# Folding the residual and LayerNorm centring into the output matmul, with the x transposes moved ahead of the edge batches

A Trainium2 kernel in raw Bass, reviewed for correctness before it was run.

## The reference

~~~python
import numpy as np
import jax
import jax.numpy as jnp
def _softmax(x, axis=-1):
    return jax.nn.softmax(x, axis=axis)
def _gelu(x):
    return jax.nn.gelu(x, approximate=True)
def _silu(x):
    return jax.nn.silu(x)
def _sigmoid(x):
    return jax.nn.sigmoid(x)
def _layernorm(x, axis=-1, eps=1e-05):
    m = jnp.mean(x, axis=axis, keepdims=True)
    v = jnp.var(x, axis=axis, keepdims=True)
    return (x - m) / jnp.sqrt(v + eps)
def _scatter_add(tgt, idx, src, axis=0):
    return tgt.at[idx].add(src)
def _segment_sum(src, seg, n):
    return jax.ops.segment_sum(src, seg, n)
kernel_name = 'mk_gnn_resnorm_d1_gnn_r8_849a8b'
def setup_inputs(seed: int=0):
    np.random.seed(seed)
    _w = jnp.asarray
    def _rec_inputs():
        import jax
        import jax.numpy as jnp
        _gk = jax.random.key(seed)
        x = -0.0005121 + 1.001 * jax.random.normal(jax.random.fold_in(_gk, 1), (12500, 32), jnp.float32)
        src = jax.random.randint(jax.random.fold_in(_gk, 2), (400000,), 0, 12500, jnp.int32)
        dst = jax.random.randint(jax.random.fold_in(_gk, 3), (400000,), 0, 12500, jnp.int32)
        _o = jnp.argsort(dst, stable=True)
        src = src[_o]
        dst = dst[_o]
        edge_attr_32 = -9.77346e-05 + 0.999888 * jax.random.normal(jax.random.fold_in(_gk, 12), (400000, 32), jnp.float32)
        return (x, src, dst, edge_attr_32)
    x, src, dst, edge_attr_32 = _rec_inputs()
    def _L0_gnn_setup():
        import jax, jax.numpy as jnp
        import numpy as np
        N_NODES = 12500
        N_EDGES = 200000
        D = 32
        key = jax.random.key(seed)
        k1, k2, k3, k4, k5 = jax.random.split(key, 5)
        node_inputs = jax.random.normal(k1, (N_NODES, D), dtype=jnp.float32)
        edge_inputs = jax.random.normal(k2, (N_EDGES, D), dtype=jnp.float32)
        src = jax.random.randint(k3, (N_EDGES,), 0, N_NODES, dtype=jnp.int32)
        dst = jax.random.randint(k4, (N_EDGES,), 0, N_NODES, dtype=jnp.int32)
        lim = 1.0 / np.sqrt(D)
        W = jax.random.uniform(k5, (D, D), minval=-lim, maxval=lim, dtype=jnp.float32)
        b = jnp.zeros((D,), dtype=jnp.float32)
        eps = jnp.zeros((1,), dtype=jnp.float32)
        return {'node_inputs': node_inputs, 'edge_inputs': edge_inputs, 'src': src, 'dst': dst, 'W': W, 'b': b, 'eps': eps}
    _L0_gnn_all = _L0_gnn_setup()
    _L0_gnn_in = {k: v for k, v in _L0_gnn_all.items() if k in ('W', 'b', 'eps')}
    del _L0_gnn_all
    return {'x': x, 'src': src, 'dst': dst, 'edge_attr_32': edge_attr_32, 'L0_gnn_W': _L0_gnn_in['W'], 'L0_gnn_b': _L0_gnn_in['b'], 'L0_gnn_eps': _L0_gnn_in['eps']}
def reference(x, src, dst, edge_attr_32, L0_gnn_W, L0_gnn_b, L0_gnn_eps):
    import jax
    import jax.numpy as jnp
    def _L0_gnn_ref(node_inputs, edge_inputs, src, dst, W, b, eps):
        import jax, jax.numpy as jnp
        import numpy as np
        N_NODES = 12500
        N_EDGES = 200000
        D = 32
        msg = jax.nn.relu(node_inputs[src] + edge_inputs)
        agg = jax.ops.segment_sum(msg, dst, num_segments=N_NODES)
        h = (1.0 + eps[0]) * node_inputs + agg
        return h @ W.T + b
    x = _layernorm(x + _L0_gnn_ref(x, edge_attr_32, src, dst, L0_gnn_W, L0_gnn_b, L0_gnn_eps), axis=-1)
    return x
_drawn_inputs = setup_inputs
def setup_inputs(seed=0):
    import zlib
    import numpy as np
    out = dict(_drawn_inputs(seed))
    spreads = {'L0_gnn_b': (0.0, 0.708)}
    factors = {}
    for name, (base, spread) in spreads.items():
        noise = np.random.default_rng([zlib.crc32(name.encode()), seed]).standard_normal(out[name].shape)
        drawn = base * np.exp(spread * noise) if base else spread * noise
        out[name] = jnp.asarray(drawn.astype(out[name].dtype))
    for name, factor in factors.items():
        out[name] = (out[name] * factor).astype(out[name].dtype)
    return out
~~~

## The kernel before

This version passed the check below.

~~~python
import concourse.bass as bass
from concourse import mybir
from contextlib import ExitStack
P = 128
def gnn_kernel(nc, x, src, dst, edge, weight, bias, eps, out):
    F32, I32 = mybir.dt.float32, mybir.dt.int32
    ALU, ACT, AX = mybir.AluOpType, mybir.ActivationFunctionType, mybir.AxisListType
    NODES, D = x.shape
    EDGES = src.shape[0]
    TILES = 25
    BATCH = P * TILES
    BATCHES = EDGES // BATCH
    RING = 4
    PEEL = RING + (BATCHES - RING) % RING
    ROUNDS = (BATCHES - PEEL) // RING
    WINDOW = 192
    WINDOWS = -(-NODES // WINDOW)
    ROW = TILES * D
    NP = 125
    NT = NODES // NP
    TGROUP = 4
    OGROUP = 10
    OGROUPS = NT // OGROUP
    LN_EPS = 1e-5
    assert EDGES == BATCH * BATCHES and NODES == NP * NT and PEEL + ROUNDS * RING == BATCHES
    assert NT % TGROUP == 0 and NT % OGROUP == 0 and BATCHES <= P
    src_v = src.rearrange("(b p j) -> b p j", p=P, j=TILES)
    dst_v = dst.rearrange("(b p j) -> p b j", p=P, j=TILES)
    dst_rows = dst.rearrange("(b e) -> b e", e=BATCH)
    edge_v = edge.rearrange("(b p j) f -> b p (j f)", p=P, j=TILES)
    x_v = x.rearrange("(p t) f -> p t f", t=NT)
    out_v = out.rearrange("(p t) f -> p t f", t=NT)
    base_dram = nc.dram_tensor("base_dram", [1, BATCHES], F32, kind="Internal").ap()
    ctx = ExitStack()
    with ctx:
        def sb(name, shape, dt=F32):
            return ctx.enter_context(nc.sbuf_tensor(name, shape, dt))
        def ps(name, shape):
            return ctx.enter_context(nc.psum_tensor(name, shape, F32))
        def sem(name):
            return ctx.enter_context(nc.semaphore(name))
        index = [sb(f"index{s}", [P, TILES], I32) for s in range(RING)]
        rows = [sb(f"rows{s}", [P, ROW]) for s in range(RING)]
        msg = [sb(f"msg{s}", [P, ROW]) for s in range(RING)]
        onehot = [sb(f"onehot{s}", [P, TILES, WINDOW]) for s in range(2)]
        win = [ps(f"win{s}", [P, 512]) for s in range(2)]
        aggT = sb("aggT", [D + 1, WINDOWS * WINDOW + WINDOW])
        x_sb = sb("x_sb", [NP, NT, D])
        rel = sb("rel", [P, BATCHES, TILES])
        base_all = sb("base_all", [P, BATCHES])
        base_row = sb("base_row", [1, BATCHES], I32)
        span_row = sb("span_row", [1, BATCHES])
        span_max = sb("span_max", [1, 1], I32)
        dst_sb = sb("dst_sb", [P, BATCHES, TILES], I32)
        dst_b = sb("dst_b", [BATCHES, BATCH], I32)
        dmin = sb("dmin", [BATCHES, 1])
        dmax = sb("dmax", [BATCHES, 1])
        base_i = sb("base_i", [BATCHES, 1], I32)
        span = sb("span", [BATCHES, 1])
        iota_sb = sb("iota_sb", [P, WINDOW], I32)
        lane_i = sb("lane_i", [P, 1], I32)
        lane = sb("lane", [P, 1])
        ident = sb("ident", [P, P])
        eps_sb = sb("eps_sb", [D, 1])
        scale = sb("scale", [D, 1])
        w_sb = sb("w_sb", [D, D])
        wb = sb("wb", [D + 1, D])
        far = sb("far", [P, TILES])
        lneps = sb("lneps", [NP, 1])
        iota = ps("iota", [P, 512])
        xT = [ps(f"xT{s}", [P, 512]) for s in range(2)]
        z = [ps(f"z{s}", [P, 512]) for s in range(2)]
        mean = sb("mean", [NP, NT])
        var = sb("var", [NP, NT])
        rstd = sb("rstd", [NP, NT])
        sq = [sb(f"sq{s}", [NP, OGROUP, D]) for s in range(2)]
        index_loaded = [sem(f"index_loaded{s}") for s in range(RING)]
        edges_loaded = [sem(f"edges_loaded{s}") for s in range(RING)]
        rows_gathered = [sem(f"rows_gathered{s}") for s in range(RING)]
        sums_ready = sem("sums_ready")
        msgs_ready = sem("msgs_ready")
        onehot_ready = sem("onehot_ready")
        win_ready = sem("win_ready")
        win_added = sem("win_added")
        dst_loaded = sem("dst_loaded")
        x_loaded = sem("x_loaded")
        small_loaded = sem("small_loaded")
        bases_ready = sem("bases_ready")
        base_written = sem("base_written")
        base_rows_loaded = sem("base_rows_loaded")
        base_all_loaded = sem("base_all_loaded")
        iota_ready = sem("iota_ready")
        ident_ready = sem("ident_ready")
        setup_step = sem("setup_step")
        wT_ready = sem("wT_ready")
        wb_ready = sem("wb_ready")
        bias_loaded = sem("bias_loaded")
        xT_ready = sem("xT_ready")
        xT_used = sem("xT_used")
        scale_ready = sem("scale_ready")
        rel_ready = sem("rel_ready")
        span_ready = sem("span_ready")
        agg_ready = sem("agg_ready")
        z_ready = sem("z_ready")
        y_ready = sem("y_ready")
        ln_step = sem("ln_step")
        sq_ready = sem("sq_ready")
        var_ready = sem("var_ready")
        std_ready = sem("std_ready")
        out_ready = sem("out_ready")
        out_stored = sem("out_stored")
        far_loaded = sem("far_loaded")
        far_gathered = sem("far_gathered")
        far_sums = sem("far_sums")
        far_msgs = sem("far_msgs")
        far_step = sem("far_step")
        far_onehot = sem("far_onehot")
        far_win = sem("far_win")
        far_added = sem("far_added")
        block = ctx.enter_context(nc.Block())
        def batches(eng, step):
            for b in range(PEEL):
                step(b, b % RING, b // RING)
            with eng.Fori(0, ROUNDS) as i:
                for u in range(RING):
                    step(i * RING + (PEEL + u), (PEEL + u) % RING, i + (PEEL + u) // RING)
        def one(ap3, b):
            return ap3[bass.ds(b, 1), :, :].rearrange("o p f -> (o p) f")
        @block.sync
        def _(sp):
            sp.dma_start(index[0][:, :], src_v[0]).then_inc(index_loaded[0], 16)
            sp.dma_start(dst_b[:, :], dst_rows).then_inc(dst_loaded, 16)
            sp.dma_start(x_sb[:, :, :], x_v).then_inc(x_loaded, 16)
            sp.dma_start(w_sb[:, :], weight).then_inc(small_loaded, 16)
            sp.dma_start(eps_sb[:, :], eps.rearrange("(a b) -> a b", a=1).to_broadcast([D, 1])).then_inc(small_loaded, 16)
            sp.dma_start(wb[D:D + 1, :], bias.rearrange("(a f) -> a f", a=1)).then_inc(bias_loaded, 16)
            def load(b, slot, use):
                first = isinstance(use, int) and use == 0
                if not first:
                    sp.wait_ge(rows_gathered[slot], use * (16 * TILES))
                if not (first and slot == 0):
                    sp.dma_start(index[slot][:, :], one(src_v, b)).then_inc(index_loaded[slot], 16)
                if not first:
                    sp.wait_ge(win_ready, b - RING + 1)
                sp.dma_start(msg[slot][:, :], one(edge_v, b)).then_inc(edges_loaded[slot], 16)
            batches(sp, load)
            sp.wait_ge(span_ready, 1)
            reach = sp.value_load(span_max[0:1, 0:1], min_val=0, max_val=NODES)
            with sp.If(reach >= WINDOW):
                with sp.Fori(0, BATCHES) as b:
                    sp.wait_ge(far_added, b * WINDOWS + 1)
                    sp.dma_start(index[0][:, :], one(src_v, b)).then_inc(far_loaded, 16)
                    sp.dma_start(msg[0][:, :], one(edge_v, b)).then_inc(far_loaded, 16)
            for g in range(OGROUPS):
                t = slice(g * OGROUP, (g + 1) * OGROUP)
                sp.wait_ge(out_ready, g + 1)
                sp.dma_start(out_v[:, t, :], x_sb[:, t, :]).then_inc(out_stored, 16)
            sp.wait_ge(out_stored, 16 * OGROUPS)
        @block.gpsimd
        def _(pool):
            nc.gpsimd.iota(iota_sb[:, :], pattern=[[1, WINDOW]], base=0, channel_multiplier=0).then_inc(iota_ready, 1)
            nc.gpsimd.iota(lane_i[:, :], pattern=[[0, 1]], base=0, channel_multiplier=1).then_inc(iota_ready, 1)
            def gather_tiles(slot, done):
                for j in range(TILES):
                    pool.indirect_dma_start(
                        rows[slot][:, j * D:(j + 1) * D], None, x,
                        bass.IndirectOffsetOnAxis(index[slot][:, j:j + 1], 0)).then_inc(done, 16)
            def gather(b, slot, use):
                if not (isinstance(use, int) and use == 0):
                    pool.wait_ge(sums_ready, b - RING + 1)
                pool.wait_ge(index_loaded[slot], use * 16 + 16)
                gather_tiles(slot, rows_gathered[slot])
            batches(pool, gather)
            pool.wait_ge(span_ready, 1)
            reach = pool.value_load(span_max[0:1, 0:1], min_val=0, max_val=NODES)
            with pool.If(reach >= WINDOW):
                with pool.Fori(0, BATCHES) as b:
                    pool.wait_ge(far_loaded, b * 32 + 32)
                    gather_tiles(0, far_gathered)
        @block.vector
        def _(dve):
            steps = [0]
            def wait_own(ins):
                steps[0] += 1
                ins.then_inc(setup_step, 1)
                dve.wait_ge(setup_step, steps[0])
            dve.wait_ge(dst_loaded, 16)
            nc.vector.tensor_reduce(dmin[:, :], dst_b[:, :], AX.X, ALU.min)
            wait_own(nc.vector.tensor_reduce(dmax[:, :], dst_b[:, :], AX.X, ALU.max))
            nc.vector.tensor_copy(base_i[:, :], dmin[:, :])
            nc.vector.tensor_tensor(span[:, :], dmax[:, :], dmin[:, :], ALU.subtract).then_inc(bases_ready, 1)
            dve.wait_ge(iota_ready, 2)
            wait_own(nc.vector.tensor_copy(lane[:, :], lane_i[:, :]))
            nc.vector.tensor_copy(iota[:, 0:WINDOW], iota_sb[:, :])
            nc.vector.tensor_scalar(ident[:, :], iota_sb[:, 0:P], lane[:, 0:1], None, ALU.is_equal).then_inc(ident_ready, 1)
            nc.vector.memset(lneps[:, :], LN_EPS)
            nc.vector.memset(aggT[D:D + 1, :], 1.0)
            wait_own(nc.vector.memset(aggT[0:D, :], 0.0))
            dve.wait_ge(base_all_loaded, 32)
            nc.vector.tensor_tensor(rel[:, :, :], dst_sb[:, :, :],
                                    base_all[:, :].rearrange("p (b o) -> p b o", o=1).to_broadcast([P, BATCHES, TILES]),
                                    ALU.subtract).then_inc(rel_ready, 1)
            dve.wait_ge(base_rows_loaded, 32)
            nc.vector.tensor_reduce(span_max[0:1, 0:1], span_row[0:1, :], AX.X, ALU.max).then_inc(span_ready, 1)
            dve.wait_ge(small_loaded, 32)
            nc.vector.tensor_scalar(scale[:, :], eps_sb[:, :], 1.0, None, ALU.add).then_inc(scale_ready, 1)
            dve.wait_ge(wT_ready, 1)
            nc.vector.tensor_copy(wb[0:D, :], z[0][0:D, 0:D]).then_inc(wb_ready, 1)
            dve.wait_ge(rel_ready, 1)
            def mark(slot2, which):
                return nc.vector.tensor_tensor(
                    onehot[slot2][:, :, :],
                    iota[:, 0:WINDOW].rearrange("p (o w) -> p o w", o=1).to_broadcast([P, TILES, WINDOW]),
                    which.to_broadcast([P, TILES, WINDOW]), ALU.is_equal)
            def add_window(b, slot2):
                base = dve.value_load(base_row[0:1, bass.ds(b, 1)], min_val=0, max_val=NODES - 1)
                dve.wait_ge(win_ready, b + 1)
                if not (isinstance(b, int) and b == 0):
                    dve.wait_ge(win_added, b)
                at = aggT[0:D, bass.ds(base, WINDOW)]
                nc.vector.tensor_tensor(at, at, win[slot2][0:D, 0:WINDOW], ALU.add).then_inc(win_added, 1)
            def batch(b, slot, use):
                first = isinstance(use, int) and use == 0
                slot2 = slot % 2
                if not (first and slot < 2):
                    dve.wait_ge(win_ready, b - 1)
                which = rel[:, bass.ds(b, 1), :].rearrange("p o j -> p (o j)").rearrange("p (j o) -> p j o", o=1)
                mark(slot2, which).then_inc(onehot_ready, 1)
                dve.wait_ge(rows_gathered[slot], use * (16 * TILES) + 16 * TILES)
                dve.wait_ge(edges_loaded[slot], use * 16 + 16)
                nc.vector.tensor_tensor(msg[slot][:, :], rows[slot][:, :], msg[slot][:, :], ALU.add).then_inc(sums_ready, 1)
                if not (first and slot == 0):
                    add_window(b - 1, (slot - 1) % 2)
            dve.wait_ge(base_rows_loaded, 32)
            batches(dve, batch)
            add_window(BATCHES - 1, (BATCHES - 1) % 2)
            dve.wait_ge(span_ready, 1)
            reach = dve.value_load(span_max[0:1, 0:1], min_val=0, max_val=NODES)
            dve.wait_ge(win_added, BATCHES)
            with dve.If(reach >= WINDOW):
                nc.vector.memset(far[:, :], 0.0).then_inc(far_added, 1)
                with dve.Fori(0, BATCHES) as b:
                    relb = rel[:, bass.ds(b, 1), :].rearrange("p o j -> p (o j)")
                    dve.wait_ge(far_gathered, b * (16 * TILES) + 16 * TILES)
                    dve.wait_ge(far_loaded, b * 32 + 32)
                    nc.vector.tensor_tensor(msg[0][:, :], rows[0][:, :], msg[0][:, :], ALU.add).then_inc(far_sums, 1)
                    nc.vector.tensor_scalar(far[:, :], relb, base_all[:, bass.ds(b, 1)], 1.0, ALU.add, ALU.add).then_inc(far_step, 1)
                    dve.wait_ge(far_step, b * (WINDOWS + 3) + 1)
                    nc.vector.scalar_tensor_tensor(far[:, :], relb, float(WINDOW), far[:, :], ALU.is_ge, ALU.mult).then_inc(far_step, 1)
                    dve.wait_ge(far_step, b * (WINDOWS + 3) + 2)
                    nc.vector.tensor_scalar(far[:, :], far[:, :], 1.0, None, ALU.subtract).then_inc(far_step, 1)
                    with dve.Fori(0, WINDOWS) as w:
                        dve.wait_ge(far_step, b * (WINDOWS + 3) + w + 3)
                        mark(0, far[:, :].rearrange("p (j o) -> p j o", o=1)).then_inc(far_onehot, 1)
                        dve.wait_ge(far_onehot, b * WINDOWS + w + 1)
                        nc.vector.tensor_scalar(far[:, :], far[:, :], float(WINDOW), None, ALU.subtract).then_inc(far_step, 1)
                        dve.wait_ge(far_win, b * WINDOWS + w + 1)
                        at = aggT[0:D, bass.ds(w * WINDOW, WINDOW)]
                        nc.vector.tensor_tensor(at, at, win[0][0:D, 0:WINDOW], ALU.add).then_inc(far_added, 1)
            aggT_v = aggT[0:D, 0:NODES].rearrange("f (p t) -> f t p", t=NT)
            dve.wait_ge(scale_ready, 1)
            for g in range(NT // TGROUP):
                at = aggT_v[:, g * TGROUP:(g + 1) * TGROUP, :]
                dve.wait_ge(xT_ready, g + 1)
                nc.vector.scalar_tensor_tensor(at, xT[g % 2][0:D, 0:TGROUP * NP].rearrange("f (t p) -> f t p", p=NP),
                                               scale[:, 0:1], at, ALU.mult, ALU.add).then_inc(agg_ready, 1)
            ln = [0]
            def own(ins):
                ln[0] += 1
                ins.then_inc(ln_step, 1)
                dve.wait_ge(ln_step, ln[0])
            for g in range(OGROUPS):
                t = slice(g * OGROUP, (g + 1) * OGROUP)
                y = x_sb[:, t, :]
                def wide(v):
                    return v[:, t].rearrange("p (t o) -> p t o", o=1).to_broadcast([NP, OGROUP, D])
                dve.wait_ge(z_ready, g + 1)
                ins = nc.vector.tensor_tensor(y, z[g % 2][0:NP, 0:OGROUP * D].rearrange("p (t f) -> p t f", f=D), y, ALU.add)
                ins.then_inc(y_ready, 1)
                dve.wait_ge(y_ready, g + 1)
                own(nc.vector.tensor_reduce(mean[:, t], y, AX.X, ALU.add))
                own(nc.vector.tensor_scalar(mean[:, t], mean[:, t], 1.0 / D, None, ALU.mult))
                own(nc.vector.tensor_tensor(y, y, wide(mean), ALU.subtract))
                own(nc.vector.tensor_tensor(sq[g % 2][:, :, :], y, y, ALU.mult))
                nc.vector.tensor_reduce(var[:, t], sq[g % 2][:, :, :], AX.X, ALU.add).then_inc(var_ready, 1)
                dve.wait_ge(std_ready, g + 1)
                own(nc.vector.reciprocal(rstd[:, t], rstd[:, t]))
                nc.vector.tensor_tensor(y, y, wide(rstd), ALU.mult).then_inc(out_ready, 1)
        @block.scalar
        def _(act):
            act.dma_start(dst_sb[:, :, :], dst_v).then_inc(base_all_loaded, 16)
            act.wait_ge(bases_ready, 1)
            act.dma_start(base_dram.rearrange("o b -> b o"), dmin[:, :]).then_inc(base_written, 16)
            act.dma_start(base_row[0:1, :], base_i[:, :]).then_inc(base_rows_loaded, 16)
            act.dma_start(span_row[0:1, :], span[:, :]).then_inc(base_rows_loaded, 16)
            act.wait_ge(base_written, 16)
            act.dma_start(base_all[:, :], base_dram.to_broadcast([P, BATCHES])).then_inc(base_all_loaded, 16)
            def relu(b, slot, use):
                act.wait_ge(sums_ready, b + 1)
                nc.scalar.activation(msg[slot][:, :], msg[slot][:, :], ACT.Relu).then_inc(msgs_ready, 1)
            batches(act, relu)
            act.wait_ge(span_ready, 1)
            reach = act.value_load(span_max[0:1, 0:1], min_val=0, max_val=NODES)
            with act.If(reach >= WINDOW):
                with act.Fori(0, BATCHES) as b:
                    act.wait_ge(far_sums, b + 1)
                    nc.scalar.activation(msg[0][:, :], msg[0][:, :], ACT.Relu).then_inc(far_msgs, 1)
            for g in range(OGROUPS):
                t = slice(g * OGROUP, (g + 1) * OGROUP)
                act.wait_ge(var_ready, g + 1)
                nc.scalar.activation(rstd[:, t], var[:, t], ACT.Sqrt, bias=lneps[:, 0:1], scale=1.0 / D).then_inc(std_ready, 1)
        @block.tensor
        def _(pe):
            pe.wait_ge(ident_ready, 1)
            pe.wait_ge(small_loaded, 32)
            nc.tensor.transpose(z[0][0:D, 0:D], w_sb[:, :], ident[0:D, 0:D]).then_inc(wT_ready, 1)
            pe.wait_ge(x_loaded, 16)
            def transpose_group(g):
                for t in range(TGROUP):
                    last = nc.tensor.transpose(xT[g % 2][0:D, t * NP:(t + 1) * NP], x_sb[:, g * TGROUP + t, :], ident[0:NP, 0:NP])
                last.then_inc(xT_ready, 1)
            def sum_tiles(slot, slot2):
                for j in range(TILES):
                    last = nc.tensor.matmul(win[slot2][0:D, 0:WINDOW], msg[slot][:, j * D:(j + 1) * D],
                                            onehot[slot2][:, j, :], start=(j == 0), stop=(j == TILES - 1))
                return last
            def batch(b, slot, use):
                if not (isinstance(use, int) and use == 0 and slot < 2):
                    pe.wait_ge(win_added, b - 1)
                pe.wait_ge(onehot_ready, b + 1)
                pe.wait_ge(msgs_ready, b + 1)
                sum_tiles(slot, slot % 2).then_inc(win_ready, 1)
            batches(pe, batch)
            pe.wait_ge(span_ready, 1)
            reach = pe.value_load(span_max[0:1, 0:1], min_val=0, max_val=NODES)
            with pe.If(reach >= WINDOW):
                with pe.Fori(0, BATCHES) as b:
                    pe.wait_ge(far_msgs, b + 1)
                    with pe.Fori(0, WINDOWS) as w:
                        pe.wait_ge(far_added, b * WINDOWS + w + 1)
                        pe.wait_ge(far_onehot, b * WINDOWS + w + 1)
                        sum_tiles(0, 0).then_inc(far_win, 1)
            for g in range(NT // TGROUP):
                if g >= 2:
                    pe.wait_ge(agg_ready, g - 1)
                transpose_group(g)
            h_v = aggT[:, 0:NODES].rearrange("f (p t) -> f t p", t=NT)
            pe.wait_ge(wb_ready, 1)
            pe.wait_ge(bias_loaded, 16)
            pe.wait_ge(agg_ready, NT // TGROUP)
            for g in range(OGROUPS):
                if g >= 2:
                    pe.wait_ge(y_ready, g - 1)
                for t in range(OGROUP):
                    last = nc.tensor.matmul(z[g % 2][0:NP, t * D:(t + 1) * D], h_v[:, g * OGROUP + t, :], wb[:, :], start=True, stop=True)
                last.then_inc(z_ready, 1)
def kernel(x, src, dst, edge_attr_32, L0_gnn_W, L0_gnn_b, L0_gnn_eps):
    import numpy as np
    import concourse.bacc as bacc
    from concourse import mybir as mb
    from concourse.bass_utils import run_bass_kernel_spmd
    given = {"x": x, "src": src, "dst": dst, "edge": edge_attr_32, "weight": L0_gnn_W, "bias": L0_gnn_b, "eps": L0_gnn_eps}
    arrays = {f"in_{n}": np.ascontiguousarray(a) for n, a in given.items()}
    nc = bacc.Bacc("TRN2", target_bir_lowering=False, num_devices=1)
    args = [nc.dram_tensor(n, a.shape, mb.dt.from_np(a.dtype), kind="ExternalInput").ap() for n, a in arrays.items()]
    out = nc.dram_tensor("out", list(x.shape), mb.dt.float32, kind="ExternalOutput").ap()
    gnn_kernel(nc, *args, out)
    r = run_bass_kernel_spmd(nc, [arrays], core_ids=[0])
    return r.results[0]["out"]
~~~

## The change

The node state becomes a 65-row matrix `hT`: rows 0–31 start as `(1 + eps) * x` and collect the windowed sums, rows 32–63 hold a plain copy of x, and row 64 is ones. The weight block `wb` stacks the centred `W.T`, `I - 1/D` and the centred bias, so that one matmul yields `x + h @ W.T + b` with its row mean already removed. The x transposes run before the edge batches, with the Vector engine writing the scaled rows and the Scalar engine the plain ones. The tail then needs only a Square on the Scalar engine, a reduction, a root, a reciprocal and a final multiply from PSUM.

~~~diff
--- before.py
+++ after.py
@@ -43,9 +43,11 @@
         rows = [sb(f"rows{s}", [P, ROW]) for s in range(RING)]
         msg = [sb(f"msg{s}", [P, ROW]) for s in range(RING)]
         onehot = [sb(f"onehot{s}", [P, TILES, WINDOW]) for s in range(2)]
         win = [ps(f"win{s}", [P, 512]) for s in range(2)]
-        aggT = sb("aggT", [D + 1, WINDOWS * WINDOW + WINDOW])
+        PAD = (WINDOWS + 1) * WINDOW
+        hT = sb("hT", [2 * D + 1, PAD])
+        aggT = hT[0:D, :]
         x_sb = sb("x_sb", [NP, NT, D])
         rel = sb("rel", [P, BATCHES, TILES])
         base_all = sb("base_all", [P, BATCHES])
         base_row = sb("base_row", [1, BATCHES], I32)
@@ -63,17 +65,18 @@
         ident = sb("ident", [P, P])
         eps_sb = sb("eps_sb", [D, 1])
         scale = sb("scale", [D, 1])
         w_sb = sb("w_sb", [D, D])
-        wb = sb("wb", [D + 1, D])
+        wb = sb("wb", [2 * D + 1, D])
+        wmean = sb("wmean", [2 * D + 1, 1])
         far = sb("far", [P, TILES])
         lneps = sb("lneps", [NP, 1])
         iota = ps("iota", [P, 512])
         xT = [ps(f"xT{s}", [P, 512]) for s in range(2)]
         z = [ps(f"z{s}", [P, 512]) for s in range(2)]
-        mean = sb("mean", [NP, NT])
         var = sb("var", [NP, NT])
         rstd = sb("rstd", [NP, NT])
+        y_sb = x_sb
         sq = [sb(f"sq{s}", [NP, OGROUP, D]) for s in range(2)]
         index_loaded = [sem(f"index_loaded{s}") for s in range(RING)]
         edges_loaded = [sem(f"edges_loaded{s}") for s in range(RING)]
         rows_gathered = [sem(f"rows_gathered{s}") for s in range(RING)]
@@ -95,15 +98,15 @@
         wT_ready = sem("wT_ready")
         wb_ready = sem("wb_ready")
         bias_loaded = sem("bias_loaded")
         xT_ready = sem("xT_ready")
-        xT_used = sem("xT_used")
         scale_ready = sem("scale_ready")
         rel_ready = sem("rel_ready")
         span_ready = sem("span_ready")
+        h_started = sem("h_started")
+        x_copied = sem("x_copied")
         agg_ready = sem("agg_ready")
         z_ready = sem("z_ready")
-        y_ready = sem("y_ready")
         ln_step = sem("ln_step")
         sq_ready = sem("sq_ready")
         var_ready = sem("var_ready")
         std_ready = sem("std_ready")
@@ -123,8 +126,13 @@
                 step(b, b % RING, b // RING)
             with eng.Fori(0, ROUNDS) as i:
                 for u in range(RING):
                     step(i * RING + (PEEL + u), (PEEL + u) % RING, i + (PEEL + u) // RING)
+        h_v = hT[:, 0:NODES].rearrange("f (p t) -> f t p", t=NT)
+        def xT_group(g):
+            return xT[g % 2][0:D, 0:TGROUP * NP].rearrange("f (t p) -> f t p", p=NP)
+        def z_group(g):
+            return z[g % 2][0:NP, 0:OGROUP * D].rearrange("p (t f) -> p t f", f=D)
         def one(ap3, b):
             return ap3[bass.ds(b, 1), :, :].rearrange("o p f -> (o p) f")
         @block.sync
         def _(sp):
@@ -132,9 +140,9 @@
             sp.dma_start(dst_b[:, :], dst_rows).then_inc(dst_loaded, 16)
             sp.dma_start(x_sb[:, :, :], x_v).then_inc(x_loaded, 16)
             sp.dma_start(w_sb[:, :], weight).then_inc(small_loaded, 16)
             sp.dma_start(eps_sb[:, :], eps.rearrange("(a b) -> a b", a=1).to_broadcast([D, 1])).then_inc(small_loaded, 16)
-            sp.dma_start(wb[D:D + 1, :], bias.rearrange("(a f) -> a f", a=1)).then_inc(bias_loaded, 16)
+            sp.dma_start(wb[2 * D:2 * D + 1, :], bias.rearrange("(a f) -> a f", a=1)).then_inc(bias_loaded, 16)
             def load(b, slot, use):
                 first = isinstance(use, int) and use == 0
                 if not first:
                     sp.wait_ge(rows_gathered[slot], use * (16 * TILES))
@@ -153,15 +161,16 @@
                     sp.dma_start(msg[0][:, :], one(edge_v, b)).then_inc(far_loaded, 16)
             for g in range(OGROUPS):
                 t = slice(g * OGROUP, (g + 1) * OGROUP)
                 sp.wait_ge(out_ready, g + 1)
-                sp.dma_start(out_v[:, t, :], x_sb[:, t, :]).then_inc(out_stored, 16)
+                sp.dma_start(out_v[:, t, :], y_sb[:, t, :]).then_inc(out_stored, 16)
             sp.wait_ge(out_stored, 16 * OGROUPS)
         @block.gpsimd
         def _(pool):
             nc.gpsimd.iota(iota_sb[:, :], pattern=[[1, WINDOW]], base=0, channel_multiplier=0).then_inc(iota_ready, 1)
             nc.gpsimd.iota(lane_i[:, :], pattern=[[0, 1]], base=0, channel_multiplier=1).then_inc(iota_ready, 1)
             def gather_tiles(slot, done):
+                pool.wait_ge(iota_ready, 2)
                 for j in range(TILES):
                     pool.indirect_dma_start(
                         rows[slot][:, j * D:(j + 1) * D], None, x,
                         bass.IndirectOffsetOnAxis(index[slot][:, j:j + 1], 0)).then_inc(done, 16)
@@ -193,20 +202,33 @@
             wait_own(nc.vector.tensor_copy(lane[:, :], lane_i[:, :]))
             nc.vector.tensor_copy(iota[:, 0:WINDOW], iota_sb[:, :])
             nc.vector.tensor_scalar(ident[:, :], iota_sb[:, 0:P], lane[:, 0:1], None, ALU.is_equal).then_inc(ident_ready, 1)
             nc.vector.memset(lneps[:, :], LN_EPS)
-            nc.vector.memset(aggT[D:D + 1, :], 1.0)
-            wait_own(nc.vector.memset(aggT[0:D, :], 0.0))
+            nc.vector.memset(hT[2 * D:2 * D + 1, :], 1.0)
+            wait_own(nc.vector.memset(hT[0:D, NODES:PAD], 0.0))
             dve.wait_ge(base_all_loaded, 32)
             nc.vector.tensor_tensor(rel[:, :, :], dst_sb[:, :, :],
                                     base_all[:, :].rearrange("p (b o) -> p b o", o=1).to_broadcast([P, BATCHES, TILES]),
                                     ALU.subtract).then_inc(rel_ready, 1)
             dve.wait_ge(base_rows_loaded, 32)
             nc.vector.tensor_reduce(span_max[0:1, 0:1], span_row[0:1, :], AX.X, ALU.max).then_inc(span_ready, 1)
             dve.wait_ge(small_loaded, 32)
-            nc.vector.tensor_scalar(scale[:, :], eps_sb[:, :], 1.0, None, ALU.add).then_inc(scale_ready, 1)
+            wait_own(nc.vector.tensor_scalar(scale[:, :], eps_sb[:, :], 1.0, None, ALU.add))
+            for g in range(NT // TGROUP):
+                dve.wait_ge(xT_ready, g + 1)
+                nc.vector.tensor_scalar(h_v[0:D, g * TGROUP:(g + 1) * TGROUP, :], xT_group(g), scale[:, 0:1], None,
+                                        ALU.mult).then_inc(h_started, 1)
             dve.wait_ge(wT_ready, 1)
-            nc.vector.tensor_copy(wb[0:D, :], z[0][0:D, 0:D]).then_inc(wb_ready, 1)
+            dve.wait_ge(bias_loaded, 16)
+            nc.vector.tensor_reduce(wmean[0:D, :], z[0][0:D, 0:D], AX.X, ALU.add)
+            wait_own(nc.vector.tensor_reduce(wmean[2 * D:2 * D + 1, :], wb[2 * D:2 * D + 1, :], AX.X, ALU.add))
+            nc.vector.tensor_scalar(wmean[0:D, :], wmean[0:D, :], 1.0 / D, None, ALU.mult)
+            wait_own(nc.vector.tensor_scalar(wmean[2 * D:2 * D + 1, :], wmean[2 * D:2 * D + 1, :], 1.0 / D, None, ALU.mult))
+            nc.vector.tensor_scalar(wb[0:D, :], z[0][0:D, 0:D], wmean[0:D, 0:1], None, ALU.subtract)
+            nc.vector.tensor_scalar(wb[D:2 * D, :], ident[D:2 * D, D:2 * D], 1.0 / D, None, ALU.subtract)
+            nc.vector.tensor_scalar(wb[2 * D:2 * D + 1, :], wb[2 * D:2 * D + 1, :], wmean[2 * D:2 * D + 1, 0:1], None,
+                                    ALU.subtract).then_inc(wb_ready, 1)
+            dve.wait_ge(h_started, NT // TGROUP)
             dve.wait_ge(rel_ready, 1)
             def mark(slot2, which):
                 return nc.vector.tensor_tensor(
                     onehot[slot2][:, :, :],
@@ -256,37 +278,19 @@
                         nc.vector.tensor_scalar(far[:, :], far[:, :], float(WINDOW), None, ALU.subtract).then_inc(far_step, 1)
                         dve.wait_ge(far_win, b * WINDOWS + w + 1)
                         at = aggT[0:D, bass.ds(w * WINDOW, WINDOW)]
                         nc.vector.tensor_tensor(at, at, win[0][0:D, 0:WINDOW], ALU.add).then_inc(far_added, 1)
-            aggT_v = aggT[0:D, 0:NODES].rearrange("f (p t) -> f t p", t=NT)
-            dve.wait_ge(scale_ready, 1)
-            for g in range(NT // TGROUP):
-                at = aggT_v[:, g * TGROUP:(g + 1) * TGROUP, :]
-                dve.wait_ge(xT_ready, g + 1)
-                nc.vector.scalar_tensor_tensor(at, xT[g % 2][0:D, 0:TGROUP * NP].rearrange("f (t p) -> f t p", p=NP),
-                                               scale[:, 0:1], at, ALU.mult, ALU.add).then_inc(agg_ready, 1)
-            ln = [0]
-            def own(ins):
-                ln[0] += 1
-                ins.then_inc(ln_step, 1)
-                dve.wait_ge(ln_step, ln[0])
+            nc.vector.memset(far[:, :], 0.0).then_inc(agg_ready, 1)
             for g in range(OGROUPS):
                 t = slice(g * OGROUP, (g + 1) * OGROUP)
-                y = x_sb[:, t, :]
-                def wide(v):
-                    return v[:, t].rearrange("p (t o) -> p t o", o=1).to_broadcast([NP, OGROUP, D])
-                dve.wait_ge(z_ready, g + 1)
-                ins = nc.vector.tensor_tensor(y, z[g % 2][0:NP, 0:OGROUP * D].rearrange("p (t f) -> p t f", f=D), y, ALU.add)
-                ins.then_inc(y_ready, 1)
-                dve.wait_ge(y_ready, g + 1)
-                own(nc.vector.tensor_reduce(mean[:, t], y, AX.X, ALU.add))
-                own(nc.vector.tensor_scalar(mean[:, t], mean[:, t], 1.0 / D, None, ALU.mult))
-                own(nc.vector.tensor_tensor(y, y, wide(mean), ALU.subtract))
-                own(nc.vector.tensor_tensor(sq[g % 2][:, :, :], y, y, ALU.mult))
+                dve.wait_ge(sq_ready, g + 1)
                 nc.vector.tensor_reduce(var[:, t], sq[g % 2][:, :, :], AX.X, ALU.add).then_inc(var_ready, 1)
                 dve.wait_ge(std_ready, g + 1)
-                own(nc.vector.reciprocal(rstd[:, t], rstd[:, t]))
-                nc.vector.tensor_tensor(y, y, wide(rstd), ALU.mult).then_inc(out_ready, 1)
+                nc.vector.reciprocal(rstd[:, t], rstd[:, t]).then_inc(ln_step, 1)
+                dve.wait_ge(ln_step, g + 1)
+                nc.vector.tensor_tensor(y_sb[:, t, :], z_group(g),
+                                        rstd[:, t].rearrange("p (t o) -> p t o", o=1).to_broadcast([NP, OGROUP, D]),
+                                        ALU.mult).then_inc(out_ready, 1)
         @block.scalar
         def _(act):
             act.dma_start(dst_sb[:, :, :], dst_v).then_inc(base_all_loaded, 16)
             act.wait_ge(bases_ready, 1)
@@ -294,8 +298,11 @@
             act.dma_start(base_row[0:1, :], base_i[:, :]).then_inc(base_rows_loaded, 16)
             act.dma_start(span_row[0:1, :], span[:, :]).then_inc(base_rows_loaded, 16)
             act.wait_ge(base_written, 16)
             act.dma_start(base_all[:, :], base_dram.to_broadcast([P, BATCHES])).then_inc(base_all_loaded, 16)
+            for g in range(NT // TGROUP):
+                act.wait_ge(xT_ready, g + 1)
+                nc.scalar.copy(h_v[D:2 * D, g * TGROUP:(g + 1) * TGROUP, :], xT_group(g)).then_inc(x_copied, 1)
             def relu(b, slot, use):
                 act.wait_ge(sums_ready, b + 1)
                 nc.scalar.activation(msg[slot][:, :], msg[slot][:, :], ACT.Relu).then_inc(msgs_ready, 1)
             batches(act, relu)
@@ -306,19 +313,27 @@
                     act.wait_ge(far_sums, b + 1)
                     nc.scalar.activation(msg[0][:, :], msg[0][:, :], ACT.Relu).then_inc(far_msgs, 1)
             for g in range(OGROUPS):
                 t = slice(g * OGROUP, (g + 1) * OGROUP)
+                act.wait_ge(z_ready, g + 1)
+                if g >= 2:
+                    act.wait_ge(var_ready, g - 1)
+                nc.scalar.activation(sq[g % 2][:, :, :], z_group(g), ACT.Square).then_inc(sq_ready, 1)
                 act.wait_ge(var_ready, g + 1)
                 nc.scalar.activation(rstd[:, t], var[:, t], ACT.Sqrt, bias=lneps[:, 0:1], scale=1.0 / D).then_inc(std_ready, 1)
         @block.tensor
         def _(pe):
             pe.wait_ge(ident_ready, 1)
             pe.wait_ge(small_loaded, 32)
             nc.tensor.transpose(z[0][0:D, 0:D], w_sb[:, :], ident[0:D, 0:D]).then_inc(wT_ready, 1)
             pe.wait_ge(x_loaded, 16)
-            def transpose_group(g):
+            for g in range(NT // TGROUP):
+                if g >= 2:
+                    pe.wait_ge(h_started, g - 1)
+                    pe.wait_ge(x_copied, g - 1)
                 for t in range(TGROUP):
-                    last = nc.tensor.transpose(xT[g % 2][0:D, t * NP:(t + 1) * NP], x_sb[:, g * TGROUP + t, :], ident[0:NP, 0:NP])
+                    last = nc.tensor.transpose(xT[g % 2][0:D, t * NP:(t + 1) * NP], x_sb[:, g * TGROUP + t, :],
+                                               ident[0:NP, 0:NP])
                 last.then_inc(xT_ready, 1)
             def sum_tiles(slot, slot2):
                 for j in range(TILES):
                     last = nc.tensor.matmul(win[slot2][0:D, 0:WINDOW], msg[slot][:, j * D:(j + 1) * D],
@@ -334,24 +349,19 @@
             pe.wait_ge(span_ready, 1)
             reach = pe.value_load(span_max[0:1, 0:1], min_val=0, max_val=NODES)
             with pe.If(reach >= WINDOW):
                 with pe.Fori(0, BATCHES) as b:
-                    pe.wait_ge(far_msgs, b + 1)
                     with pe.Fori(0, WINDOWS) as w:
+                        pe.wait_ge(far_msgs, b + 1)
                         pe.wait_ge(far_added, b * WINDOWS + w + 1)
                         pe.wait_ge(far_onehot, b * WINDOWS + w + 1)
                         sum_tiles(0, 0).then_inc(far_win, 1)
-            for g in range(NT // TGROUP):
-                if g >= 2:
-                    pe.wait_ge(agg_ready, g - 1)
-                transpose_group(g)
-            h_v = aggT[:, 0:NODES].rearrange("f (p t) -> f t p", t=NT)
             pe.wait_ge(wb_ready, 1)
-            pe.wait_ge(bias_loaded, 16)
-            pe.wait_ge(agg_ready, NT // TGROUP)
+            pe.wait_ge(x_copied, NT // TGROUP)
+            pe.wait_ge(agg_ready, 1)
             for g in range(OGROUPS):
                 if g >= 2:
-                    pe.wait_ge(y_ready, g - 1)
+                    pe.wait_ge(out_ready, g - 1)
                 for t in range(OGROUP):
                     last = nc.tensor.matmul(z[g % 2][0:NP, t * D:(t + 1) * D], h_v[:, g * OGROUP + t, :], wb[:, :], start=True, stop=True)
                 last.then_inc(z_ready, 1)
 def kernel(x, src, dst, edge_attr_32, L0_gnn_W, L0_gnn_b, L0_gnn_eps):
~~~

## The check

The check is the build for the chip, then a run in the instruction-level simulator with its race detector on. The run must end, and the outputs must be finite and agree with the reference within bounds. The ways it can end:

A. it passes
B. a data race: two accesses to the same memory (SBUF, PSUM or DRAM) that nothing orders, a PSUM bank conflict among them
C. a semaphore race: a wait that different increments can meet, or an increment or clear that is not ordered with a wait and can change what the wait sees
D. deadlock or hang: instructions wait on each other for ever, whether the build finds the cycle, the simulator stops, or the run times out
E. NaN or inf turns up in an output or on the way
F. wrong values: finite, but they differ from the reference by more than the check allows
G. a read of memory that was never written or still holds another tile's data, or an access out of bounds
H. the build refuses the kernel: no space, an operand or instruction that the hardware rules do not allow, or a check of the builder such as low-precision accumulation
I. the chip stops the program with an error

## The review, before the run

Sizes: 125 batches, PEEL 5, ROUNDS 30, 25 transpose groups, 10 output groups, PAD = 67·192 = 12864.

**Algebra and layout: safe.**
- `z[0]` holds W.T, so reducing its rows and scaling by 1/D gives the mean over outputs. Subtracting it centres the product.
- `ident[D:2*D, D:2*D]` is the identity block, so the x rows give x minus its mean. Row 64 gives the centred bias.
- `h_v` maps (t, p) to column p·100+t, which matches node p·100+t in `x_v`.

**Uninitialised reads: safe.**
- The 25 groups fill all 12500 columns of rows 0–31 and 32–63, and row 64 is memset.
- Windows that run past column 12500 meet `memset(hT[0:D, NODES:PAD], 0.0)`.
- Rows 32–63 of `wmean` stay unwritten but are never read.

**Vector engine's own read-after-write: safe.** `scale` and both `wmean` stages go through `wait_own`. Each unsignalled instruction there precedes a signalled one on the same queue. `dve.wait_ge(h_started, NT // TGROUP)` covers `hT` before `add_window`. `ln_step` covers `rstd`.

**wb: safe.** `bias_loaded` precedes the in-place centring of row 64. PE waits for `wb_ready` before reading `wb` and before overwriting `z[0]`.

**hT into the matmul: safe.** `x_copied` reaches 25. `agg_ready` comes from a memset queued after `dve.wait_ge(win_added, BATCHES)` and the far branch.

**Deadlock: none found.** PE needs `h_started` and `x_copied` at g-1 for group g, while both readers need only `xT_ready` at g+1. Neither reader depends on a batch at that point. The Scalar engine issues the base loads before its copy loop, so the Vector engine can reach its own loop.

**Tail: safe.**
- PE reuses `z[g % 2]` after `out_ready` ≥ g-1. That value implies the Square of group g-2 has finished, through `sq_ready`.
- The Vector multiply follows the Square of its own group through `sq_ready`, `var_ready` and `std_ready`. The next Square uses the other bank.
- `sq` reuse is guarded by `var_ready` ≥ g-1.
- `y_sb` aliases `x_sb`, whose last transposes are ordered by `xT_ready`.

**Far path.** About 100 nodes fall in 3200 sorted edges, so the span stays below 192 and the branch is not taken. Moving the `far_msgs` wait adds no risk. The extra `iota_ready` wait on Pool is met by its two iotas.

**Build.** The PSUM tensors fill seven banks. Start partitions are 0, 32 and 64. The semaphore count is unchanged, and `mean` is gone while `wmean` is small.

**Least trusted place: the two readers of `xT[g % 2]`.**
- The Vector engine does `dve.wait_ge(xT_ready, g + 1)` and reads `xT_group(g)`. The Scalar engine does `act.wait_ge(xT_ready, g + 1)` and reads the same group with `nc.scalar.copy`.
- Both take partitions 0–31 of one 2 KiB bank. Neither waits for the other; `h_started` and `x_copied` only hold PE back.
- The overlap is real in time. The Scalar engine may finish groups 0 and 1 early, but group 2 needs `h_started` ≥ 1. From then on PE releases each group to both engines, and they read 500 columns from one bank together.
- The Trainium skill's PSUM page says two different engines on one bank and quadrant collide even when both only read, with an error raised and wrong data returned. `xT` is double-buffered against PE, which does nothing for this pair.
- The old kernel never read PSUM from the Scalar engine, so its pass says nothing here.
- An ordering is missing: for example the copy of group g waiting for `h_started` ≥ g+1.

The remaining doubt is whether the detector counts two unordered reads as a bank conflict. If it flags only pairs with a write, nothing else found here stops the kernel.

Chances: A 41%, B 50%, C 2%, D 1%, E 1%, F 1%, G 1%, H 2%, I 1%.

Forecast: B

## The result

The version failed with a data race.

~~~text
PsumBankConflict: PSUM bank conflict (core 0): DVE READ(xT0) and the earlier Activation READ(xT0) both use PSUM bank 3, partitions 0-31, and nothing orders them: the earlier instruction is Activation instruction #6 and engine DVE is only synchronized with Activation instructions through #0. Two engines may not access one 2048-byte PSUM bank within the same 32-partition quadrant at the same time, reads included and whether or not their bytes overlap (here partitions 0-31 on Activation and 0-31 on DVE): the bank is one single-ported RAM per partition and the hardware does not arbitrate. On trn2 the NEFF runs to completion and NRT reports TRAINIUM_NC_ERROR_TYPE_PSUM_COLLISION (NRT_EXEC_COMPLETED_WITH_ERR, code 1004), a colliding read can return corrupted data and a colliding Activation or DVE write is mostly dropped; measured for every pairing of a PE write, an Activation read or write and a DVE read or write in one block, clean across quadrants and across banks. Order the two with a semaphore wait, or put them on different banks. (neuron-cc's scheduler fences such pairs, in a pass concourse does not run; Tile serializes the accesses to each PSUM bank.)
Prior Instruction I-1545 : ACT TensorCopy wait:S[xT_ready]>=1 out=[dt.float32@hT_set+411648:[[12864, 32], [1, 4], [100, 125]]] in=[dt.float32@xT0_set:[[512, 32], [1, 500]]]  update:S[x_copied]++1
Current Instruction I-1062 : DVE TensorScalarPtr wait:S[xT_ready]>=1 out=[dt.float32@hT_set:[[12864, 32], [1, 4], [100, 125]]] in=[dt.float32@xT0_set:[[512, 32], [1, 500]], dt.float32@scale_set:[[1, 32], [1, 1]]] op0=AluOpType.mult reverse0=False op1=AluOpType.bypass reverse1=False apply_transpose=False is_tensor_scalar_addr=False is_scalar_tensor_tensor=False is_tensor_tensor_scan=False negate_second_output=False  update:S[h_started]++1
~~~

## The repair

A later version passed the same check. Against the failing version:

~~~diff
--- before.py
+++ after.py
@@ -213,10 +213,8 @@
             nc.vector.tensor_reduce(span_max[0:1, 0:1], span_row[0:1, :], AX.X, ALU.max).then_inc(span_ready, 1)
             dve.wait_ge(small_loaded, 32)
             wait_own(nc.vector.tensor_scalar(scale[:, :], eps_sb[:, :], 1.0, None, ALU.add))
-            for g in range(NT // TGROUP):
-                dve.wait_ge(xT_ready, g + 1)
-                nc.vector.tensor_scalar(h_v[0:D, g * TGROUP:(g + 1) * TGROUP, :], xT_group(g), scale[:, 0:1], None,
-                                        ALU.mult).then_inc(h_started, 1)
+            dve.wait_ge(x_copied, NT // TGROUP)
+            nc.vector.tensor_scalar(aggT[:, 0:NODES], hT[D:2 * D, 0:NODES], scale[:, 0:1], None, ALU.mult).then_inc(h_started, 1)
             dve.wait_ge(wT_ready, 1)
             dve.wait_ge(bias_loaded, 16)
             nc.vector.tensor_reduce(wmean[0:D, :], z[0][0:D, 0:D], AX.X, ALU.add)
@@ -227,7 +225,7 @@
             nc.vector.tensor_scalar(wb[D:2 * D, :], ident[D:2 * D, D:2 * D], 1.0 / D, None, ALU.subtract)
             nc.vector.tensor_scalar(wb[2 * D:2 * D + 1, :], wb[2 * D:2 * D + 1, :], wmean[2 * D:2 * D + 1, 0:1], None,
                                     ALU.subtract).then_inc(wb_ready, 1)
-            dve.wait_ge(h_started, NT // TGROUP)
+            dve.wait_ge(h_started, 1)
             dve.wait_ge(rel_ready, 1)
             def mark(slot2, which):
                 return nc.vector.tensor_tensor(
@@ -328,7 +326,6 @@
             pe.wait_ge(x_loaded, 16)
             for g in range(NT // TGROUP):
                 if g >= 2:
-                    pe.wait_ge(h_started, g - 1)
                     pe.wait_ge(x_copied, g - 1)
                 for t in range(TGROUP):
                     last = nc.tensor.transpose(xT[g % 2][0:D, t * NP:(t + 1) * NP], x_sb[:, g * TGROUP + t, :],
~~~

## Which parts matter

Each of these was run through the same check:

- only the part of the repair at lines 216 to 219 (from `for g in range(NT // TGROUP):`) of the failing version: deadlocked ("DeadlockException: Deadlock detected! / simulate(): machine quiescent with 18 timeline(s) still parked — deadlock: /   core 0 I-1062: parked on SemWait { wait: SyncWait { sync_type: semaphore, id: 135, ant_name: Some("x_copied"), wait_mode: sem_ge_imm, wait_value: Some(25), wait_reg: None }, receive_overhead_ns: 7 }")
- only the part of the repair at lines 230 to 230 (from `dve.wait_ge(h_started, NT // TGROUP)`) of the failing version: failed with a data race, as before
- only the part of the repair at lines 331 to 331 (from `pe.wait_ge(h_started, g - 1)`) of the failing version: failed with a data race ("PsumBankConflict: PSUM bank conflict (core 0): DVE READ(xT0) and the earlier PE WRITE(xT0) both use PSUM bank 3, partitions 0-31, and nothing orders them: the earlier instruction is PE instruction #77 and engine DVE is only synchronized with PE instructions through #5. Two engines may not access one 2048-byte PSUM bank within the same 32-partition quadrant at the same time, reads included and whether or not their bytes overlap (here partitions 0-31 on PE and 0-31 on DVE): the bank is one single-ported RAM per partition and the hardware does not arbitrate")
- the repair without its part at lines 216 to 219 (from `for g in range(NT // TGROUP):`) of the failing version: failed with a data race ("PsumBankConflict: PSUM bank conflict (core 0): DVE READ(xT0) and the earlier PE WRITE(xT0) both use PSUM bank 3, partitions 0-31, and nothing orders them: the earlier instruction is PE instruction #77 and engine DVE is only synchronized with PE instructions through #5. Two engines may not access one 2048-byte PSUM bank within the same 32-partition quadrant at the same time, reads included and whether or not their bytes overlap (here partitions 0-31 on PE and 0-31 on DVE): the bank is one single-ported RAM per partition and the hardware does not arbitrate")
- the repair without its part at lines 230 to 230 (from `dve.wait_ge(h_started, NT // TGROUP)`) of the failing version: deadlocked ("DeadlockException: Deadlock detected! / simulate(): machine quiescent with 10 timeline(s) still parked — deadlock: /   core 0 I-1076: parked on SemWait { wait: SyncWait { sync_type: semaphore, id: 134, ant_name: Some("h_started"), wait_mode: sem_ge_imm, wait_value: Some(25), wait_reg: None }, receive_overhead_ns: 11 }")
- the repair without its part at lines 331 to 331 (from `pe.wait_ge(h_started, g - 1)`) of the failing version: deadlocked ("DeadlockException: Deadlock detected! / simulate(): machine quiescent with 18 timeline(s) still parked — deadlock: /   core 0 I-1062: parked on SemWait { wait: SyncWait { sync_type: semaphore, id: 135, ant_name: Some("x_copied"), wait_mode: sem_ge_imm, wait_value: Some(25), wait_reg: None }, receive_overhead_ns: 7 }")

## Why

The conflict is between two readers. In the changed version the Vector engine runs `dve.wait_ge(xT_ready, g + 1)` and reads `xT_group(g)` in its scaling `tensor_scalar`. The Scalar engine runs `act.wait_ge(xT_ready, g + 1)` and reads the same group in `nc.scalar.copy`. Both take partitions 0–31 of `xT[g % 2]`, which is one bank. The semaphores `h_started` and `x_copied` are waited on by PE. The only other wait on either during this phase is the Vector engine's own `dve.wait_ge(h_started, NT // TGROUP)`, after its loop. So within a group neither reader waits for the other.

The two printed instructions are the first trip of each loop. Both carry `wait:S[xT_ready]>=1`. The Scalar output offset 411648 is 32 · 12864, which is partition 32, column 0. The Vector output starts at offset 0. Both read 500 columns of `xT0` in bank 3. The report says the Vector engine is synchronised with Activation only through instruction #0, and the copy is #6. The rule counts two reads, so the absence of a write does not help.

The repair removes the second reader. At lines 216–219 the Vector loop is replaced by `dve.wait_ge(x_copied, NT // TGROUP)` and one multiply from `hT[D:2 * D, 0:NODES]` into `aggT[:, 0:NODES]`. That source is SBUF, and the wait covers all 25 copies. Only PE and the Scalar engine now touch `xT`. They are ordered by `xT_ready` one way and by `x_copied` ≥ g-1 the other. This cures the fault rather than hiding it.

The other two lines do not touch the bank, but the first cannot stand without them.

- With lines 216–219 alone, the run deadlocks at the Vector wait for `x_copied` ≥ 25. In code order that wait stands before the only increment of `h_started`. PE's first `pe.wait_ge(h_started, g - 1)` is at g = 2, needs 1, and stands before that group's transposes. The Scalar copy of g = 2 needs those transposes, so the three form a cycle. The parked Vector wait is printed; the other two positions are read from the code. The repair without line 331 parks at the same place.
- Without line 230, the Vector engine waits for `h_started` ≥ 25, while the new code increments it once. The run shows that wait parked.
- Line 331 alone makes things worse: PE no longer waits for the Vector reader. The report becomes a PE write of `xT0` against a Vector read. The repair without lines 216–219 gives the same message.
- Line 230 alone leaves the race as before.

So all three parts are needed for this form of the repair, and 216–219 is the part that removes the conflict.

A smaller change would keep both PSUM readers and have the Scalar copy of group g wait for `h_started` ≥ g+1. By the code this makes no cycle, since the Vector trip needs only `xT_ready`. Not run.

The evidence does not settle whether the two reads overlap in time. It also does not show why the runs that drop PE's wait while keeping the Vector loop report PE instead of the Scalar engine.

## On a chip

It can do harm on a chip: the Trainium skill's PSUM page reports that a ScalarE read and a VectorE read that overlap in one bank and quadrant raise `PSUM_COLLISION`, end with status 1004 and can return wrong data. The tool message says the same. Whether these reads meet in time on a given run is not shown, but the code has nothing to keep them apart.

## The review in hindsight

The review was right on letter and place. The deciding step was listing every reader of `xT[g % 2]` and asking what orders the readers with each other: "Neither waits for the other; `h_started` and `x_copied` only hold PE back." The tool's message reports the same missing order, with instruction names.

One step was looser than needed. The review argued that the overlap becomes real from group 2, after the Scalar engine may have finished groups 0 and 1. The check reported group 0, where a Scalar read that came earlier sufficed because nothing ordered it. The missing order alone decided the matter; no estimate of timing was required.

The 41% left on a pass came from doubt whether the detector counts two unordered reads; the page the review cited counts reads against reads on the chip, and the detector did too. Its suggested extra wait was not run; the repair moved the Vector read to SBUF instead. No run contradicts its finding of no deadlock: the failing run was reported as a race, and the deadlocks appear only in partial repairs.

## What to carry to other kernels

When a change gives a PSUM tile a second consumer on another engine, check the order between the consumers as well as between each consumer and the producer. Double-buffering against PE does not separate two readers of the same buffer, and the Trainium skill's PSUM page counts two reads by different engines in one bank and quadrant at the same time as a collision. When a reader is then moved behind a later semaphore, revisit every wait on the semaphore it used to raise: here a leftover wait in PE closed a cycle, and a leftover count of 25 could never be met by one increment.
